# A change to a kernel

A Trainium2 kernel in raw Bass. Each change is traced through the code before it is run; then its result is given, and at the end why.

## The inputs

From the reference program:

~~~python
kernel_name = 'mk_hybrid_d1_jaxref_r8_807b40'
~~~

The reference program's inputs, by name, type and shape:

~~~text
L0_attn_a_x: float32 [2, 2048, 128]
L0_attn_a_w_qkv: float32 [128, 3072]
L0_attn_a_w_conv: float32 [16, 1, 13, 1]
L0_attn_a_w_fc: float32 [1024, 128]
L0_attn_a_b_fc: float32 [128]
L0_attn_b_W_attn: float32 [128, 384]
L0_attn_b_b_attn: float32 [384]
L0_attn_b_W_proj: float32 [128, 128]
L0_attn_b_b_proj: float32 [128]
L0_ffn_w_gate: float32 [352, 128]
L0_ffn_w_up: float32 [352, 128]
L0_ffn_w_down: float32 [128, 352]
~~~

## The kernel

This version passes the check below. Parts that the changes do not touch are left out, as marked.

~~~python
from contextlib import ExitStack
import concourse.bass as bass
from concourse import mybir
F32 = mybir.dt.float32
BF16 = mybir.dt.bfloat16
ALU = mybir.AluOpType
ACT = mybir.ActivationFunctionType
AX = mybir.AxisListType.X
P = 128
B, N = 2, 2048
NT = N // P
TILES = B * NT
H, DH, M = 16, 64, 32
SEG = N // M
HM = H * M
KW = 13
HALO = KW // 2
WO = 114
WI = WO + 2 * HALO
NW = 3
GRP = NW * WO
NG = -(-N // GRP)
NPAD = NG * GRP + 2 * HALO
HG = 4
U = HG * B
CH = H * DH // P
ITERS = 6
F = 352
FK = (P, P, F - 2 * P)
BLK = 16
PN = TILES // 2
QN = TILES // 4
FILL = 4
HB, D = 16, 8
QD = 4
QW = QD * P
RG = 4
HR = HB // RG
VW = D + HR * D
RND = 4194304.0
RND_MIN = RND * (1.0 + 2.0 ** -7)
GATE_BANK, X_BANK, T_BANK, OUT_BANK = 0, 7, 5, 5
FRONT_A, FRONT_B, SCORE_BANK, STATE_BANK, NUM_BANK = 7, 0, 1, 5, 6
ATT_FILL = {13: -4, 19: -3, 25: -2, 31: -1}
LIN_FILL = {27: -4, 28: -3, 29: -2, 31: -1}
TIE = 1.0 - 2.0 ** -23
SQ = (RND / 6.0) ** 0.5
def build(nc, x_d, wqkv_d, wqkvT_d, band_d, wfc_d, bfc_d, wattn_d, battn_d, wproj_d, bproj_d,
          wg_d, wu_d, wd_d, eye_d, scaled_eye_d, tri_d, blockmask_d, headones_d, rowhead_d, valid_d, centre_d, out_d):
    with ExitStack() as ctx:
        def sb(name, shape, dt=F32):
            return ctx.enter_context(nc.sbuf_tensor(name, shape, dt))
        class Signals(dict):
            def __missing__(self, name):
                self[name] = ctx.enter_context(nc.semaphore(name))
                return self[name]
        s = Signals()
        def need(eng, name, value):
            if not (isinstance(value, int) and value <= 0):
                eng.wait_ge(s[name], value)
        X = sb("X", [P, TILES, P])
# ... lines 62 to 69 left out
        def part(n):
            used[0] += n
            return arena[:, used[0] - n:used[0]]
        AT = arena[:, :].rearrange("p (g n) -> p g n", g=HG)
        XN = part(TILES * P).rearrange("p (t c) -> p t c", c=P)
# ... lines 75 to 79 left out
        XNT = xnt[:, :].rearrange("p (b n) -> p b n", b=B)
# ... lines 81 to 122 left out
        NWT = 6 * P + F
# ... lines 124 to 131 left out
        xblk = sb("xblk", [P, 3, QD * P // BLK])
        hblk = [sb("hblk0", [P, 3, 2 * F // BLK]), sb("hblk1", [P, 3, 2 * F // BLK])]
# ... lines 134 to 152 left out
        state, ynT = ([part(P) for _ in range(2)] for _ in range(2))
        qbd = [t[:, :].rearrange("p (h t) -> p h t", t=QW) for t in (wqkv, sb("qbd1", [P, HR * QW]))]
        vbd = [t[:, 0:QD * HB * VW].rearrange("p (k n) -> p k n", k=QD) for t in (early0, early1)]
        ps = ctx.enter_context(nc.psum_tensor("ps", [P, 8, 512], F32))
        psf = ps[:, :, :].rearrange("p a b -> p (a b)")
        def banks(k, n, width):
            return psf[:, k * 512:(k + n) * 512].rearrange("p (u n) -> p u n", n=width)
        def ffn_tiles(p, n):
            return p * TILES + n
        def ffn_pairs(p, n):
            return p * PN + n
        def ffn_quads(p, n):
            return p * QN + n
        def x_bank(q):
            return T_BANK if q > 0 else GATE_BANK
        def up_banks(r):
            return ps[:, 1 + 2 * (r % 2):3 + 2 * (r % 2), 0:F]
        def lin_states(n):
            return n - n // NT if n > 0 else 0
        block = ctx.enter_context(nc.Block())
        @block.sync
        def _(sp):
            xv = x_d.rearrange("b (t p) c -> p (b t) c", p=P)
            for q in range(TILES // QD):
                sp.dma_start(X[:, q * QD:(q + 1) * QD, :], xv[:, q * QD:(q + 1) * QD, :]).then_inc(s[f"x_loaded{q}"], 16)
            sp.wait_ge(s["wn_zeroed"], 1)
            for j, w in enumerate((wg_d, wu_d)):
                sp.dma_start(wn[:, 3 * j * P:(3 * j + 2) * P].rearrange("p (c n) -> p c n", n=P),
                             w[0:2 * P, :].rearrange("(c p) n -> p c n", p=P)).then_inc(s["ffn_loaded"], 16)
                sp.dma_start(wn[0:FK[2], (3 * j + 2) * P:(3 * j + 3) * P], w[2 * P:F, :]).then_inc(s["ffn_loaded"], 16)
            sp.dma_start(wn[:, 6 * P:NWT], wd_d).then_inc(s["ffn_loaded"], 16)
            for t, d in ((eye, eye_d), (kI, scaled_eye_d), (valid, valid_d), (tri, tri_d), (blockmask, blockmask_d),
# ... lines 185 to 194 left out
                sp.dma_start(bias_qk[:, k:k + 1], battn_d[k * P:(k + 1) * P].rearrange("(p a) -> p a", a=1)).then_inc(s["b_loaded"], 16)
            sp.dma_start(bias_v[:, :], battn_d[2 * P:3 * P].rearrange("(a n) -> a n", a=1).to_broadcast([P, P])).then_inc(s["b_loaded"], 16)
            sp.dma_start(wproj[:, :], wproj_d).then_inc(s["b_loaded"], 16)
            sp.dma_start(bproj[:, :], bproj_d.rearrange("(a n) -> a n", a=1).to_broadcast([P, P])).then_inc(s["b_loaded"], 16)
            ov = out_d.rearrange("b (t p) c -> p (b t) c", p=P)
            for k in range(QN):
                sp.wait_ge(s["f_x_done"], ffn_pairs(1, 2 * k + 2))
                sp.dma_start(ov[:, QD * k:QD * (k + 1), :], X[:, QD * k:QD * (k + 1), :]).then_inc(s["stored"], 16)
            sp.wait_ge(s["stored"], 16 * QN)
        @block.gpsimd
        def _(g):
            tt = nc.gpsimd.tensor_tensor
            def blocks(t):
                return t.rearrange("p (k j) -> p k j", j=BLK)
            def ffn(p):
                def scales(name, b, n):
                    g.wait_ge(s[name + "_absmax"], n)
                    nc.gpsimd.tensor_scalar(out=b[:, 2, :], in0=b[:, 0, :], scalar1=1.0 / 6.0, scalar2=1e-12, op0=ALU.mult,
                                            op1=ALU.max).then_inc(s[name + "_scale"], 1)
                def quantise_x(q):
                    n = ffn_quads(p, q)
                    g.wait_ge(s["fx_moved"], n + 1)
                    need(g, "fx_quant", n)
                    tt(out=xgrid, in0=xmoved, in1=xoff[:, :], op=ALU.subtract).then_inc(s["fx_grid"], 1)
                    g.wait_ge(s["fx_grid"], n + 1)
                    need(g, "fx_T", n)
                    tt(out=blocks(xquant.rearrange("p k c -> p (k c)")), in0=blocks(xgrid),
                       in1=xblk[:, 2, :].unsqueeze(2).broadcast_to([P, QD * P // BLK, BLK]), op=ALU.mult).then_inc(s["fx_quant"], 1)
                def quantise_h(r):
                    n, k = ffn_pairs(p, r), r % 2
                    g.wait_ge(s["fh_moved"], n + 1)
                    need(g, "fh_quant", n)
                    tt(out=hgrid, in0=hmoved[k], in1=hoff[k][:, :], op=ALU.subtract).then_inc(s["fh_grid"], 1)
                    g.wait_ge(s["fh_grid"], n + 1)
                    need(g, "fh_T", n - 1)
                    tt(out=blocks(hquant[k].rearrange("p k n -> p (k n)")), in0=blocks(hgrid),
                       in1=hblk[k][:, 2, :].unsqueeze(2).broadcast_to([P, 2 * F // BLK, BLK]), op=ALU.mult).then_inc(s["fh_quant"], 1)
                def residual(r):
                    g.wait_ge(s["f_down_copied"], ffn_pairs(p, r + 1))
                    tt(out=X[:, 2 * r:2 * r + 2, :], in0=X[:, 2 * r:2 * r + 2, :], in1=down[r % 2],
                       op=ALU.add).then_inc(s["f_x_done"], 1)
                def step(r):
                    q = (r + FILL) // 2
                    if r % 2 == 0 and q < QN:
                        need(g, "fx_quant", ffn_quads(p, q))
                        scales("fx", xblk, ffn_quads(p, q + 1))
                    if 0 <= r < PN:
                        need(g, "fh_quant", ffn_pairs(p, r - 1))
                        scales("fh", hblk[r % 2], ffn_pairs(p, r + 1))
                    if 0 <= r - 1 < PN:
                        quantise_h(r - 1)
                    if r % 2 and q < QN:
                        quantise_x(q)
                    if p == 0 and 0 <= r - 3 < PN:
                        residual(r - 3)
                    if p == 0 and r >= 6 and r % 2 == 0:
                        layernorm_moments(2, (r - 6) // 2)
                return step
            g.memset(wn, 0.0).then_inc(s["wn_zeroed"], 1)
            for b in range(B):
                g.memset(XNT[:, b, 0:HALO], 0.0)
                g.memset(XNT[:, b, HALO + N:NPAD], 0.0)
            for k, c in enumerate((1e-5, -0.5, -1.0, RND * 4.0 / 3.0)):
                g.memset(lnc[:, k:k + 1], c)
# ... lines 259 to 264 left out
            def layernorm_moments(p, q):
                g.wait_ge(s["stats_done"], p * TILES + (q + 1) * QD)
                tiles = slice(q * QD, (q + 1) * QD)
                def const(k):
                    return lnc[:, k:k + 1].broadcast_to([P, QD])
                steps = ((0, mv[:, tiles, 1], const(0), ALU.add), (1, ln[:, 0, tiles], const(1), ALU.pow),
                         (2, mv[:, tiles, 0], const(2), ALU.mult), (3, ln[:, 2, tiles], ln[:, 1, tiles], ALU.mult))
                for k, (o, i0, i1, op) in enumerate(steps):
                    if k in (1, 3):
                        g.wait_ge(s["moment_step"], p * TILES + q * QD + k)
                    tt(out=ln[:, o, tiles], in0=i0, in1=i1, op=op).then_inc(s["moment_step"], 1)
# ... lines 276 to 280 left out
            tt(out=blocks(wq), in0=blocks(wn), in1=blk[:, 2, :].unsqueeze(2).broadcast_to([P, NWT // BLK, BLK]),
               op=ALU.mult).then_inc(s["w_quant"], 1)
            g.wait_ge(s["a_loaded"], 16 * 5)
            g.wait_ge(s["consts_loaded"], 16 * 8)
# ... lines 285 to 293 left out
            def lin_norm(q):
                g.wait_ge(s["moment_step"], 2 * TILES + (q + 1) * QD)
                need(g, "lin_xT_done", q)
                for k in range(QD):
                    t = q * QD + k
                    last = nc.gpsimd.tensor_scalar(out=xb[:, k, :], in0=X[:, t, :], scalar1=rstd[:, t:t + 1],
                                                   scalar2=shift[:, t:t + 1], op0=ALU.mult, op1=ALU.add)
                last.then_inc(s["lin_xb_done"], 1)
                g.wait_ge(s["lin_xb_done"], q + 1)
                tt(out=X[:, q * QD:(q + 1) * QD, :], in0=X[:, q * QD:(q + 1) * QD, :],
                   in1=bproj[:, :].unsqueeze(1).broadcast_to([P, QD, P]), op=ALU.add).then_inc(s["lin_bias_added"], 1)
            def lin_cap(q, t, ready, done):
                g.wait_ge(s[ready], q + 1)
                nc.gpsimd.tensor_scalar(out=t, in0=t, scalar1=1.0, scalar2=0.0, op0=ALU.min, op1=ALU.max).then_inc(s[done], 1)
            def lin_qk(q):
                g.wait_ge(s["lin_kcum_done"], q + 1)
                need(g, "lin_den_done", q)
                tt(out=qk, in0=phq[q % 2], in1=kcum[q % 2], op=ALU.mult).then_inc(s["lin_qk_done"], 1)
            def lin_select(n):
                g.wait_ge(s["lin_raw_copied"], n + 1)
                need(g, "lin_num_done", n - 1)
                nc.gpsimd.affine_select(out=masked[n % 2][:, 8:16, :], in_=raw.rearrange("p (h t) -> p h t", t=P),
                                        pattern=[[0, 8], [1, P]], compare_op=ALU.is_ge, fill=0.0, base=0,
                                        channel_multiplier=-1).then_inc(s["lin_masked_pool"], 1)
# ... lines 318 to 356 left out
        def _(a):
            act = nc.scalar.activation
            def held(name, value):
                a.wait_ge(s[name], value)
                a.nop(nofuse=True)
# ... lines 362 to 397 left out
            def att3_exp(n, b):
                held("s3_max", n + 1)
                act(P3, psf[:, 0:N], ACT.Exp, bias=m3[:, 0, b:b + 1],
                    accum_out=m3[:, 1, b:b + 1]).then_inc(s["s3_exp"], 1)
            def att3_copies(n):
                for k in (1, 3):
                    held("p3T_done", 4 * n + k + 1)
                    act(P3T[:, 4 * k:4 * k + 4, :], banks(5, 1, P), ACT.Copy).then_inc(s["p3T_copied_act"], 1)
            def att3_value(n, b, hg):
                held("av_done", n + 1)
                held("s3_recip", n + 1)
                act(y3[:, bass.ds(2 * hg + b, 1), :], ps[:, 6, 0:P].unsqueeze(1), ACT.Copy,
                    scale=m3[:, 2, b:b + 1]).then_inc(s["y3_done"], 1)
            def stage_g3(hg):
                act(g3s[:, :, :], G3[:, :, bass.ds(hg * P, P)], ACT.Copy).then_inc(s["g3_staged"], 1)
# ... lines 413 to 432 left out
            def att1_stage(b, i):
                act(xw[:, :], xnt[:, bass.ds(i * GRP + b * NPAD, GRP + 2 * HALO)], ACT.Copy).then_inc(s["xw_staged"], 1)
            def att1_exp(n):
                for w in range(NW):
                    held("s1_shifted", NW * n + w + 1)
                    act(S1v[:, w, :], S1v[:, w, :], ACT.Exp).then_inc(s["s1_exp"], 1)
            def att1_copy(n):
                held("conv_done", n + 1)
                act(AT[:, :, bass.ds(n * GRP, GRP)], ps[:, 4:8, 0:GRP], ACT.Copy).then_inc(s["conv_copied"], 1)
# ... lines 442 to 455 left out
            def ffn(p):
                def normalise(q):
                    n = ffn_quads(p, q)
                    a.wait_ge(s["moment_step"], (p + p + 1) * TILES + (q + 1) * QD)
                    need(a, "fx_moved", n)
                    for k in range(QD):
                        t = q * QD + k
                        last = act(ps[:, X_BANK, k * P:(k + 1) * P], X[:, t, :], ACT.Identity, scale=rstd[:, t:t + 1],
                                   bias=shift[:, t:t + 1])
                    last.then_inc(s["fx_norm"], 1)
                def xT_copy(q):
                    n = ffn_quads(p, q)
                    a.wait_ge(s["fx_T"], n + 1)
                    need(a, "f_up", ffn_tiles(p, (q - 1) * QD))
                    act(xT[q % 2], ps[:, x_bank(q), :].rearrange("p (k c) -> p k c", k=QD), ACT.Copy).then_inc(s["fx_T_copied"], 1)
                def silu(t):
                    n = ffn_tiles(p, t)
                    a.wait_ge(s["f_gate"], n + 1)
                    need(a, "f_h", n - 1)
                    act(sil[t % 2], ps[:, GATE_BANK, 0:F], ACT.Silu).then_inc(s["f_silu"], 1)
                def hT_copy(r):
                    n = ffn_pairs(p, r)
                    need(a, "f_down", n - 1)
                    for k in range(2):
                        a.wait_ge(s["fh_T"], 2 * n + k + 1)
                        act(hT[r % 2][:, k, :, :], ps[:, T_BANK + k, 0:3 * P].rearrange("p (c n) -> p c n", c=3),
                            ACT.Copy).then_inc(s["fh_T_copied"], 1)
                def down_copy(r):
                    n = ffn_pairs(p, r)
                    a.wait_ge(s["f_down"], n + 1)
                    need(a, "f_x_done", n - 1)
                    act(down[r % 2], ps[:, T_BANK + 1, 0:2 * P].rearrange("p (k c) -> p k c", k=2), ACT.Copy).then_inc(s["f_down_copied"], 1)
                def offset_x(q):
                    n = ffn_quads(p, q)
                    a.wait_ge(s["fx_ratio"], n + 1)
                    need(a, "fx_grid", n)
                    act(xoff[:, :], ps[:, X_BANK, :], ACT.Abs, scale=RND).then_inc(s["fx_abs"], 1)
                def offset_h(r):
                    n = ffn_pairs(p, r)
                    a.wait_ge(s["fh_ratio"], n + 1)
                    need(a, "fh_grid", n - 1)
                    act(hoff[r % 2][:, :].rearrange("p (k n) -> p k n", k=2), up_banks(r), ACT.Abs, scale=RND).then_inc(s["fh_abs"], 1)
                def step(r):
                    q = (r + FILL) // 2
                    if r == -FILL:
                        normalise(0)
                    if 0 <= r - 2 < PN:
                        hT_copy(r - 2)
                    if 0 <= r + 1 < PN:
                        silu(2 * r + 2)
                    if 0 <= r - 2 < PN and p == 0:
                        down_copy(r - 2)
                    if r % 2 == 0 and 0 < q <= QN:
                        xT_copy(q - 1)
                    if 0 <= r + 1 < PN:
                        silu(2 * r + 3)
                    if 0 <= r < PN:
                        offset_h(r)
                    if r % 2 == 0 and q < QN:
                        offset_x(q)
                    if r % 2 and q + 1 < QN:
                        normalise(q + 1)
                return step
            step0, step1 = ffn(0), ffn(1)
            def lin_xbT(q):
                a.wait_ge(s["lin_xT_done"], q + 1)
                need(a, "lin_v_done", q)
                act(xbT, ps[:, FRONT_A, :], ACT.Copy).then_inc(s["lin_xbT_copied"], 1)
            def lin_exps(q):
                a.wait_ge(s["lin_q_done"], q + 1)
                need(a, "lin_phq_done", q)
                act(eq, ps[:, FRONT_B, :], ACT.Exp, bias=bias_qk[:, 0:1]).then_inc(s["lin_eq_done"], 1)
                a.wait_ge(s["lin_k_done"], q + 1)
                need(a, "lin_phk_done", q)
                act(ek, ps[:, FRONT_A, :], ACT.Exp, bias=bias_qk[:, 1:2]).then_inc(s["lin_ek_done"], 1)
            def lin_pk(q):
                a.wait_ge(s["lin_pkT_done"], q + 1)
                need(a, "lin_state_added", lin_states((q - 1) * QD))
                act(pk[q % 2], ps[:, FRONT_A, :].rearrange("p (k c) -> p k c", c=P), ACT.Copy).then_inc(s["lin_pk_copied"], 1)
            def lin_spread(q):
                a.wait_ge(s["lin_rden_done"], q + 1)
                need(a, "lin_rdenT_done", q)
                act(rdenB.rearrange("p (k h i) -> p k h i", k=QD, i=D), rden.unsqueeze(3).broadcast_to([P, QD, HB, D]),
                    ACT.Copy).then_inc(s["lin_rden_spread"], 1)
            def lin_raw(n):
                a.wait_ge(s["lin_s23_done"], n + 1)
                need(a, "lin_masked_pool", n)
                act(raw.rearrange("p (a n) -> p a n", a=2), ps[:, SCORE_BANK + 2:SCORE_BANK + 4, :], ACT.Copy).then_inc(s["lin_raw_copied"], 1)
            def lin_yT(n):
                a.wait_ge(s["lin_num_done"], n + 1)
                need(a, "lin_proj_done", n - 1)
                act(ynT[n % 2], ps[:, NUM_BANK, 0:P], ACT.Copy).then_inc(s["lin_yT_copied"], 1)
# ... lines 548 to 562 left out
            for n in range(TILES):
# ... lines 564 to 576 left out
                if n in LIN_FILL:
                    if LIN_FILL[n] == -FILL:
                        a.wait_ge(s["lin_qn_done"], QN)
                    step1(LIN_FILL[n])
            for r in range(PN + 3):
                step1(r)
        @block.vector
        def _(v):
            tt, ts, stt = nc.vector.tensor_tensor, nc.vector.tensor_scalar, nc.vector.scalar_tensor_tensor
            reduce, copy, recip = nc.vector.tensor_reduce, nc.vector.tensor_copy, nc.vector.reciprocal
            def tile_stats(p, t):
                nc.vector.bn_stats(out=stats[:, t, :], in_=X[:, t, :]).then_inc(s["stats_raw"], 1)
                v.wait_ge(s["stats_raw"], p * TILES + t + 1)
                nc.vector.bn_aggr(out=mv[:, t, :], in_=stats[:, t, :]).then_inc(s["stats_done"], 1)
            def normalise_quad(q):
                v.wait_ge(s["moment_step"], (q + 1) * QD)
                for t in range(q * QD, (q + 1) * QD):
                    ts(out=XN[:, t, :], in0=X[:, t, :], scalar1=rstd[:, t:t + 1], scalar2=shift[:, t:t + 1],
                       op0=ALU.mult, op1=ALU.add).then_inc(s["xn_done"], 1)
            for q in range(TILES // QD):
                v.wait_ge(s[f"x_loaded{q}"], 16)
# ... lines 598 to 603 left out
            def by_block(t):
                return t.rearrange("p (k j) -> p k j", j=BLK)
            reduce(out=blk[:, 0, :], in_=by_block(wn), axis=AX, op=ALU.max, apply_absolute_value=True).then_inc(s["w_chain"], 1)
            v.wait_ge(s["w_chain"], 1)
            ts(out=blk[:, 2, :], in0=blk[:, 0, :], scalar1=1.0 / 6.0, scalar2=1e-12, op0=ALU.mult,
               op1=ALU.max).then_inc(s["w_chain"], 1)
            v.wait_ge(s["w_chain"], 2)
            recip(out=blk[:, 1, :], in_=blk[:, 2, :]).then_inc(s["w_chain"], 1)
            v.wait_ge(s["w_chain"], 3)
            stt(out=by_block(kv), in0=by_block(wn), scalar=TIE, in1=blk[:, 1, :].unsqueeze(2).broadcast_to([P, NWT // BLK, BLK]),
                op0=ALU.mult, op1=ALU.mult).then_inc(s["w_chain"], 1)
            v.wait_ge(s["w_abs"], 1)
            ts(out=offset[:, :], in0=offset[:, :], scalar1=RND_MIN, scalar2=None, op0=ALU.max).then_inc(s["w_chain"], 1)
            v.wait_ge(s["w_chain"], 5)
            tt(out=prod, in0=kv, in1=offset[:, :], op=ALU.add).then_inc(s["w_chain"], 1)
            for b in range(B):
                v.wait_ge(s["xnT_copied"], NT // 4 * (b + 1))
                reduce(out=xl[:, b, :], in_=XNT[:, b, HALO:HALO + N].rearrange("p (m l) -> p m l", l=SEG),
                       axis=AX, op=ALU.add).then_inc(s["landmark_sums"], 1)
            v.wait_ge(s["sim2_done"], 1)
            for c in range(4):
# ... lines 625 to 627 left out
            v.wait_ge(s["sim2_copied"], 1)
            reduce(out=a2s[:, 0, :], in_=a2[:, :, :], axis=AX, op=ALU.max).then_inc(s["a2_chain"], 1)
            v.wait_ge(s["a2_chain"], 1)
            tt(out=a2[:, :, :], in0=a2[:, :, :], in1=a2s[:, 0, :].unsqueeze(2).broadcast_to([P, U, M]),
               op=ALU.subtract).then_inc(s["a2_shifted"], 1)
            v.wait_ge(s["a2_exp"], 1)
            reduce(out=a2s[:, 1, :], in_=a2[:, :, :], axis=AX, op=ALU.add).then_inc(s["a2_chain"], 1)
            v.wait_ge(s["a2_chain"], 2)
            recip(out=a2s[:, 2, :], in_=a2s[:, 1, :]).then_inc(s["a2_chain"], 1)
            v.wait_ge(s["a2_chain"], 3)
            tt(out=a2[:, :, :], in0=a2[:, :, :], in1=a2s[:, 2, :].unsqueeze(2).broadcast_to([P, U, M]),
               op=ALU.mult).then_inc(s["a2_chain"], 1)
            v.wait_ge(s["a2_chain"], 4)
            v.wait_ge(s["filled"], 1)
            for c in range(4):
                last = copy(out=a_bd[32 * c:32 * c + 32, :, 32 * c:32 * c + 32], in_=a2[32 * c:32 * c + 32, :, :])
            last.then_inc(s["abd_done"], 1)
            reduce(out=a2s[:, 3, :], in_=a2[:, :, :], axis=AX, op=ALU.add).then_inc(s["a2_chain"], 1)
            v.wait_ge(s["a2_chain"], 5)
            reduce(out=small[:, 0:1], in_=a2s[:, 3, :], axis=AX, op=ALU.max).then_inc(s["a2_chain"], 1)
            v.wait_ge(s["aT_copied"], 1)
            reduce(out=a2s[:, 4, :], in_=aT_bd, axis=AX, op=ALU.add).then_inc(s["a2_chain"], 1)
            v.wait_ge(s["a2_chain"], 7)
            reduce(out=small[:, 1:2], in_=a2s[:, 4, :], axis=AX, op=ALU.max).then_inc(s["sums_done"], 1)
            v.wait_ge(s["sums_rows_done"], 1)
            reduce(out=row[:, 0:2], in_=ps[0:1, 6, 0:2 * P].rearrange("p (k n) -> p k n", n=P), axis=AX,
                   op=ALU.max).then_inc(s["a2_chain"], 1)
            v.wait_ge(s["a2_chain"], 8)
            tt(out=row[:, 2:3], in0=row[:, 0:1], in1=row[:, 1:2], op=ALU.mult).then_inc(s["a2_chain"], 1)
            v.wait_ge(s["a2_chain"], 9)
            recip(out=row[:, 3:4], in_=row[:, 2:3]).then_inc(s["norm_done"], 1)
# ... lines 659 to 661 left out
            ts(out=z, in0=aT_bd, scalar1=small[:, 2:3], scalar2=None, op0=ALU.mult)
            ts(out=zT[:, :, :], in0=a_bd, scalar1=small[:, 2:3], scalar2=None, op0=ALU.mult).then_inc(s["z0_done"], 1)
            with v.Fori(0, ITERS) as i:
                for hf in range(2):
# ... lines 666 to 673 left out
                for hf in range(2):
                    v.wait_ge(s["zT_done"], 2 * i + hf + 1)
                    ts(out=zT[:, 4 * hf:4 * hf + 4, :], in0=banks(6 + hf, 1, P), scalar1=0.25, scalar2=None,
                       op0=ALU.mult).then_inc(s["zT_copied"], 1)
            def att3_max(n, b):
                v.wait_ge(s["s3_done"], n + 1)
                reduce(out=m3[:, 0, b:b + 1], in_=psf[:, 0:N], axis=AX, op=ALU.max, negate=True).then_inc(s["s3_max"], 1)
            def att3_copies(n, b):
                for k in (0, 2):
                    v.wait_ge(s["p3T_done"], 4 * n + k + 1)
                    ts(out=P3T[:, 4 * k:4 * k + 4, :], in0=banks(4, 1, P), scalar1=1.0, scalar2=None,
                       op0=ALU.mult).then_inc(s["p3T_copied_dve"], 1)
                v.wait_ge(s["s3_exp"], n + 1)
                recip(out=m3[:, 2, b:b + 1], in_=m3[:, 1, b:b + 1]).then_inc(s["s3_recip"], 1)
# ... lines 688 to 696 left out
            def att1(n, i):
                v.wait_ge(s["s1_done"], n + 1)
                reduce(out=r1[:, 0, :], in_=psf[0:WI, 0:NW * HM].rearrange("p (k m) -> p k m", m=M), axis=AX,
                       op=ALU.max).then_inc(s["s1_max"], 1)
                v.wait_ge(s["s1_max"], n + 1)
                def heads(t):
                    return t.rearrange("p (h m) -> p h m", m=M)
                def spread(k, w):
                    return r1[:, k, w * H:(w + 1) * H].unsqueeze(2).broadcast_to([WI, H, M])
# ... lines 706 to 715 left out
                tt(out=r1[:, 3, :].rearrange("p (w h) -> p w h", h=H),
                   in0=r1[:, 2, :].rearrange("p (w h) -> p w h", h=H),
                   in1=valid[:, bass.ds(i * NW, NW)].unsqueeze(2).broadcast_to([WI, NW, H]),
                   op=ALU.mult).then_inc(s["s1_scale"], 1)
                v.wait_ge(s["s1_scale"], n + 1)
                need(v, "conv_done", n)
                for w in range(NW):
                    tt(out=heads(A1v[:, w, :]), in0=heads(S1v[:, w, :]), in1=spread(3, w),
                       op=ALU.mult).then_inc(s["a1_done"], 1)
            for b in range(B):
                att1(b * NG, 0)
                with v.Fori(1, NG) as i:
                    att1(i + b * NG, i)
            def att_out(n):
                v.wait_ge(s["att_out_done"], n + 1)
                tt(out=X[:, n, :], in0=ps[:, OUT_BANK + n % 2, 0:P], in1=X[:, n, :], op=ALU.add).then_inc(s["att_x_done"], 1)
            def ffn(p):
                def pair(t):
                    return t.rearrange("p (k n) -> p k n", k=2)
                def blocks(t):
                    return t.rearrange("p k (b j) -> p k b j", j=BLK)
                def inverse(name, b, n):
                    v.wait_ge(s[name + "_scale"], n + 1)
                    recip(out=b[:, 1, :], in_=b[:, 2, :]).then_inc(s[name + "_inverse"], 1)
                def x_blocks():
                    return ps[:, X_BANK:X_BANK + 1, :]
                def absmax_x(q):
                    n = ffn_quads(p, q)
                    v.wait_ge(s["fx_norm"], n + 1)
                    reduce(out=xblk[:, 0, :].unsqueeze(1), in_=blocks(x_blocks()), axis=AX, op=ALU.max,
                           apply_absolute_value=True).then_inc(s["fx_absmax"], 1)
                def ratio_x(q):
                    n = ffn_quads(p, q)
                    inverse("fx", xblk, n)
                    v.wait_ge(s["fx_inverse"], n + 1)
                    stt(out=blocks(x_blocks()), in0=blocks(x_blocks()), scalar=TIE,
                        in1=xblk[:, 1, :].unsqueeze(1).unsqueeze(3).broadcast_to([P, 1, QD * P // BLK, BLK]), op0=ALU.mult,
                        op1=ALU.mult).then_inc(s["fx_ratio"], 1)
                def clamp(name, off, n):
                    v.wait_ge(s[name + "_abs"], n + 1)
                    ts(out=off[:, :], in0=off[:, :], scalar1=RND_MIN, scalar2=None, op0=ALU.max).then_inc(s[name + "_offset"], 1)
                def move_x(q):
                    n = ffn_quads(p, q)
                    clamp("fx", xoff, n)
                    v.wait_ge(s["fx_offset"], n + 1)
                    need(v, "fx_grid", n)
                    tt(out=xmoved, in0=ps[:, X_BANK, :], in1=xoff[:, :], op=ALU.add).then_inc(s["fx_moved"], 1)
                def gated(t):
                    n = ffn_tiles(p, t)
                    v.wait_ge(s["f_silu"], n + 1)
                    v.wait_ge(s["f_up"], n + 1)
                    up = up_banks(t // 2)[:, t % 2, :]
                    tt(out=up, in0=up, in1=sil[t % 2], op=ALU.mult).then_inc(s["f_h"], 1)
                def absmax_h(r):
                    v.wait_ge(s["f_h"], ffn_tiles(p, 2 * r + 2))
                    reduce(out=pair(hblk[r % 2][:, 0, :]), in_=blocks(up_banks(r)), axis=AX, op=ALU.max,
                           apply_absolute_value=True).then_inc(s["fh_absmax"], 1)
                def ratio_h(r):
                    n = ffn_pairs(p, r)
                    v.wait_ge(s["fh_inverse"], n + 1)
                    stt(out=blocks(up_banks(r)), in0=blocks(up_banks(r)), scalar=TIE,
                        in1=pair(hblk[r % 2][:, 1, :]).unsqueeze(3).broadcast_to([P, 2, F // BLK, BLK]), op0=ALU.mult,
                        op1=ALU.mult).then_inc(s["fh_ratio"], 1)
                def move_h(r):
                    n = ffn_pairs(p, r)
                    clamp("fh", hoff[r % 2], n)
                    v.wait_ge(s["fh_offset"], n + 1)
                    need(v, "fh_grid", n - 1)
                    tt(out=pair(hmoved[r % 2]), in0=up_banks(r), in1=pair(hoff[r % 2][:, :]), op=ALU.add).then_inc(s["fh_moved"], 1)
                def residual(r):
                    v.wait_ge(s["f_down"], ffn_pairs(p, r + 1))
                    tt(out=X[:, 2 * r:2 * r + 2, :], in0=ps[:, T_BANK + 1, 0:2 * P].rearrange("p (k c) -> p k c", k=2),
                       in1=X[:, 2 * r:2 * r + 2, :], op=ALU.add).then_inc(s["f_x_done"], 1)
                def step(r):
                    q = (r + FILL) // 2
                    if 0 <= r < PN:
                        gated(2 * r)
                        gated(2 * r + 1)
                        absmax_h(r)
                    if r % 2 == 0 and q < QN:
                        absmax_x(q)
                    if r % 2 and q < QN:
                        move_x(q)
                    if p == 1 and 0 <= r - 2 < PN:
                        residual(r - 2)
                    if 0 <= r < PN:
                        inverse("fh", hblk[r % 2], ffn_pairs(p, r))
                        ratio_h(r)
                    if r % 2 == 0 and q < QN:
                        ratio_x(q)
                    if p == 0 and 0 <= r - 4 < PN:
                        v.wait_ge(s["f_x_done"], ffn_pairs(p, r - 3))
                        tile_stats(2, 2 * r - 8)
                        tile_stats(2, 2 * r - 7)
                    if 0 <= r < PN:
                        move_h(r)
                return step
            step0, step1 = ffn(0), ffn(1)
            def lin_phi(q):
                v.wait_ge(s["lin_eq_capped"], q + 1)
                need(v, "lin_qk_done", q - 1)
                stt(out=phq[q % 2], in0=ps[:, FRONT_B, :], scalar=bias_qk[:, 2:3], in1=eq, op0=ALU.add,
                    op1=ALU.max).then_inc(s["lin_phq_done"], 1)
                v.wait_ge(s["lin_ek_capped"], q + 1)
                need(v, "lin_s23_done", (q - 1) * QD)
                stt(out=phk[q % 2], in0=ps[:, FRONT_A, :], scalar=bias_qk[:, 3:4], in1=ek, op0=ALU.add,
                    op1=ALU.max).then_inc(s["lin_phk_done"], 1)
            def lin_scan(q):
                v.wait_ge(s["lin_phk_done"], q + 1)
                need(v, "lin_qk_done", q - 1)
                fresh = q % (NT // QD) == 0
                if not fresh:
                    v.wait_ge(s["lin_kcum_done"], q)
                nc.vector.tensor_tensor_scan(out=kcum[q % 2], data0=one[:, 0:1].broadcast_to([P, QW]), data1=phk[q % 2],
                                             initial=0.0 if fresh else kcum[1 - q % 2][:, QW - 1:QW], op0=ALU.mult,
                                             op1=ALU.add).then_inc(s["lin_kcum_done"], 1)
            def lin_v(q):
                v.wait_ge(s["lin_v_done"], q + 1)
                need(v, "lin_num_done", (q - 1) * QD)
                need(v, "lin_state_added", lin_states((q - 1) * QD))
                tt(out=vbd[q % 2].rearrange("p k (h w) -> p k h w", w=VW)[:, :, :, 0:D],
                   in0=ps[:, FRONT_B, :].rearrange("p (k h j) -> p k h j", k=QD, j=D),
                   in1=bias_v[:, :].rearrange("p (h j) -> p h j", j=D).unsqueeze(1).broadcast_to([P, QD, HB, D]),
                   op=ALU.add).then_inc(s["lin_v_copied"], 1)
            def lin_den(q):
                v.wait_ge(s["lin_den_done"], q + 1)
                ts(out=den, in0=ps[:, FRONT_B, 0:QD * HB].rearrange("p (k h) -> p k h", h=HB), scalar1=1e-6, scalar2=None,
                   op0=ALU.add).then_inc(s["lin_den_copied"], 1)
                v.wait_ge(s["lin_den_copied"], q + 1)
                need(v, "lin_rden_spread", q)
                recip(out=rden, in_=den).then_inc(s["lin_rden_done"], 1)
            def lin_qbd(q):
                v.wait_ge(s["lin_rdenT_done"], q + 1)
                need(v, "lin_num_done", (q - 1) * QD)
                tt(out=qn[q % 2], in0=ps[:, FRONT_A, :], in1=phq[q % 2], op=ALU.mult).then_inc(s["lin_qn_done"], 1)
                v.wait_ge(s["lin_qn_done"], q + 1)
                for h in range(HR):
                    last = ts(out=qbd[q % 2][:, h, :], in0=qn[q % 2], scalar1=rowhead[:, h:h + 1], scalar2=None, op0=ALU.mult)
                last.then_inc(s["lin_qbd_done"], 1)
            def lin_mask(n):
                v.wait_ge(s["lin_s01_done"], n + 1)
                need(v, "lin_num_done", n - 1)
                tt(out=masked[n % 2][:, 0:8, :], in0=psf[:, SCORE_BANK * QW:(SCORE_BANK + 2) * QW].rearrange("p (h t) -> p h t", t=P),
                   in1=tri[:, :].unsqueeze(1).broadcast_to([P, 8, P]), op=ALU.mult).then_inc(s["lin_masked_dve"], 1)
            def lin_state(n):
                v.wait_ge(s["lin_state_added"], lin_states(n + 1))
                need(v, "lin_num_done", n)
                tt(out=state[(n + 1) % 2], in0=ps[:, STATE_BANK, 0:P], in1=blockmask[:, :], op=ALU.mult).then_inc(s["lin_state_copied"], 1)
            def lin_out(n):
                v.wait_ge(s["lin_proj_done"], n + 1)
                v.wait_ge(s["lin_bias_added"], n // QD + 1)
                tt(out=X[:, n, :], in0=ps[:, NUM_BANK, 0:P], in1=X[:, n, :], op=ALU.add).then_inc(s["lin_x_done"], 1)
            def lin_stats(n):
                v.wait_ge(s["lin_x_done"], n + 1)
                tile_stats(3, n)
            v.wait_ge(s["b_loaded"], 16 * 6)
            v.wait_ge(s["vbd_zeroed"], 2)
            ts(out=bias_qk[:, 2:4], in0=bias_qk[:, 0:2], scalar1=1.0, scalar2=None, op0=ALU.add).then_inc(s["lin_bias_qk"], 1)
            v.wait_ge(s["lin_bias_qk"], 1)
            v.wait_ge(s["bfc_added"], 1)
# ... lines 876 to 922 left out
        def _(pe):
# ... lines 924 to 981 left out
            def product(bank, lhsT, rhs, hf, name):
                for u in range(4):
                    last = mm(banks(bank + hf, 1, P)[:, u, :], lhsT[:, 4 * hf + u, :], rhs[:, 4 * hf + u, :],
                              start=True, stop=True)
                last.then_inc(s[name], 1)
# ... lines 987 to 1005 left out
            def att3_scores(n, b, hg):
                pe.wait_ge(s["g3_staged"], hg + 1)
                for k in range(4):
                    last = mm(ps[:, k, :], g3s[:, b, :], XNT[:, b, HALO + 512 * k:HALO + 512 * (k + 1)], start=True, stop=True)
                last.then_inc(s["s3_done"], 1)
            def att3_transposes(n):
                pe.wait_ge(s["s3_exp"], n + 1)
                for k in range(4):
                    need(pe, "p3T_copied_act" if k % 2 else "p3T_copied_dve", 2 * n + k // 2)
                    for t in range(4):
                        last = tp(banks(4 + k % 2, 1, P)[:, t, :], P3[:, (4 * k + t) * P:(4 * k + t + 1) * P], eye[:, :])
                    last.then_inc(s["p3T_done"], 1)
            def att3_values(n, b):
                pe.wait_ge(s["p3T_copied_dve"], 2 * n + 2)
                pe.wait_ge(s["p3T_copied_act"], 2 * n + 2)
                need(pe, "y3_done", n)
                for t in range(NT):
                    last = mm(ps[:, 6, 0:P], P3T[:, t, :], XN[:, b * NT + t, :], start=(t == 0), stop=(t == NT - 1))
                last.then_inc(s["av_done"], 1)
            def att3_pair(n, hg, last=False):
                att3_transposes(n)
                att3_scores(n + 1, 1, hg)
                att3_values(n, 0)
                att3_transposes(n + 1)
                if not last:
                    att3_scores(n + 2, 0, hg + 1)
                att3_values(n + 1, 1)
# ... lines 1033 to 1054 left out
            def att1_scores(n, b):
                pe.wait_ge(s["xw_staged"], n + 1)
                need(pe, "s1_shifted", NW * n)
                for w in range(NW):
                    last = mm(ps[0:WI, w, :], xw[:, w * WO:w * WO + WI], G1[:, b, :], start=True, stop=True)
                last.then_inc(s["s1_done"], 1)
            def att1_conv(n):
                pe.wait_ge(s["a1_done"], NW * n + NW)
                need(pe, "conv_copied", n)
                for w in range(NW):
                    for g in range(HG):
                        for c in range(4):
                            h = 4 * g + c
                            last = mm(ps[32 * c:32 * c + 32, 4 + g, w * WO:(w + 1) * WO], A1v[:, w, h * M:(h + 1) * M],
                                      band[:, h, :], start=True, stop=True)
                last.then_inc(s["conv_done"], 1)
# ... lines 1071 to 1079 left out
            def att_out(n):
                b, t = divmod(n, NT)
                need(pe, "att_x_done", n - 1)
                for g in range(HG):
                    last = mm(ps[:, OUT_BANK + n % 2, 0:P], AT[:, g, b * NG * GRP + t * P:b * NG * GRP + (t + 1) * P], W3[:, B * g + b, :],
                              start=(g == 0), stop=(g == HG - 1))
                last.then_inc(s["att_out_done"], 1)
            def ffn(p):
                def x_transposes(q, r):
                    n = ffn_quads(p, q)
                    pe.wait_ge(s["fx_quant"], n + 1)
                    need(pe, "fh_T_copied", 2 * ffn_pairs(p, min(max(r - 1, 0), PN)))
                    for k in range(QD):
                        last = tp(ps[:, x_bank(q), k * P:(k + 1) * P], xquant[:, k, :], eye[:, :])
                    last.then_inc(s["fx_T"], 1)
                def gate_up(t):
                    n, r = ffn_tiles(p, t), t // 2
                    pe.wait_ge(s["fx_T_copied"], ffn_quads(p, t // QD + 1))
                    need(pe, "f_silu", n)
                    x = xT[t // QD % 2][:, t % QD, :]
                    mm(ps[:, GATE_BANK, 0:F], x, wguT[:, 0:F], start=True, stop=True).then_inc(s["f_gate"], 1)
                    need(pe, "fh_moved", ffn_pairs(p, max(r - 1, 0)))
                    mm(up_banks(r)[:, t % 2, :], x, wguT[:, F:2 * F], start=True, stop=True).then_inc(s["f_up"], 1)
                def h_transposes(r):
                    n = ffn_pairs(p, r)
                    pe.wait_ge(s["fh_quant"], n + 1)
                    need(pe, "fx_T_copied", ffn_quads(p, min((r + 5) // 2, QN)))
                    need(pe, "fh_T_copied", 2 * n)
                    for k in range(2):
                        if k == 1:
                            need(pe, "f_x_done" if p else "f_down_copied", n)
                        for c in range(3):
                            last = tp(ps[0:FK[c], T_BANK + k, c * P:(c + 1) * P], hquant[r % 2][:, k, c * P:c * P + FK[c]], eye[:, :])
                        last.then_inc(s["fh_T"], 1)
                def down_mms(r):
                    n = ffn_pairs(p, r)
                    pe.wait_ge(s["fh_T_copied"], 2 * n + 2)
                    for k in range(2):
                        for c in range(3):
                            last = mm(ps[:, T_BANK + 1, k * P:(k + 1) * P], hT[r % 2][0:FK[c], k, c, :], wdT[0:FK[c], c, :],
                                      start=(c == 0), stop=(c == 2))
                    last.then_inc(s["f_down"], 1)
                def step(r):
                    q = (r + FILL) // 2
                    if 0 <= r + 1 < PN:
                        gate_up(2 * r + 2)
                    if 0 <= r - 2 < PN:
                        down_mms(r - 2)
                    if r % 2 == 0 and 0 < q <= QN:
                        x_transposes(q - 1, r)
                    if 0 <= r + 1 < PN:
                        gate_up(2 * r + 3)
                    if 0 <= r - 1 < PN:
                        h_transposes(r - 1)
                return step
            step0, step1 = ffn(0), ffn(1)
            def lin_transposes(q):
                pe.wait_ge(s["lin_xb_done"], q + 1)
                need(pe, "lin_qn_done", q)
                for k in range(QD):
                    last = tp(ps[:, FRONT_A, k * P:(k + 1) * P], xb[:, k, :], eye[:, :])
                last.then_inc(s["lin_xT_done"], 1)
            def lin_qk_mms(q):
                pe.wait_ge(s["lin_xbT_copied"], q + 1)
                need(pe, "lin_den_copied", q)
                mm(ps[:, FRONT_B, :], wattn[:, 0:P], xbT, start=True, stop=True).then_inc(s["lin_q_done"], 1)
                mm(ps[:, FRONT_A, :], wattn[:, P:2 * P], xbT, start=True, stop=True).then_inc(s["lin_k_done"], 1)
            def lin_v_mms(q):
                pe.wait_ge(s["lin_phq_done"], q + 1)
                for k in range(QD):
                    last = mm(ps[:, FRONT_B, k * P:(k + 1) * P], xbT[:, k * P:(k + 1) * P], wattn[:, 2 * P:3 * P], start=True, stop=True)
                last.then_inc(s["lin_v_done"], 1)
                pe.wait_ge(s["lin_phk_done"], q + 1)
                for k in range(QD):
                    last = tp(ps[:, FRONT_A, k * P:(k + 1) * P], phk[q % 2][:, k * P:(k + 1) * P], eye[:, :])
                last.then_inc(s["lin_pkT_done"], 1)
            def lin_den_mms(q):
                pe.wait_ge(s["lin_qk_done"], q + 1)
                pe.wait_ge(s["lin_v_copied"], q + 1)
                for k in range(QD):
                    last = mm(ps[:, FRONT_B, k * HB:(k + 1) * HB], qk[:, k * P:(k + 1) * P], headones[:, :], start=True, stop=True)
                last.then_inc(s["lin_den_done"], 1)
            def lin_rdenT(q):
                pe.wait_ge(s["lin_rden_spread"], q + 1)
                pe.wait_ge(s["lin_pk_copied"], q + 1)
                for k in range(QD):
                    last = tp(ps[:, FRONT_A, k * P:(k + 1) * P], rdenB[:, k * P:(k + 1) * P], eye[:, :])
                last.then_inc(s["lin_rdenT_done"], 1)
            def lin_scores(n):
                q, k = divmod(n, QD)
                pe.wait_ge(s["lin_qbd_done"], q + 1)
                need(pe, "lin_masked_dve", n)
                for r in range(RG):
                    if r == 2:
                        need(pe, "lin_raw_copied", n)
                    last = mm(ps[:, SCORE_BANK + r, :].rearrange("p (h t) -> p h t", t=P), phk[q % 2][32 * r:32 * r + 32, k * P:(k + 1) * P],
                              qbd[q % 2][32 * r:32 * r + 32, :, k * P:(k + 1) * P], start=True, stop=True)
                    if r == 1:
                        last.then_inc(s["lin_s01_done"], 1)
                last.then_inc(s["lin_s23_done"], 1)
# ... lines 1180 to 1195 left out
            def lin_state_mm(n):
                q, k = divmod(n, QD)
                pe.wait_ge(s["lin_pk_copied"], q + 1)
                need(pe, "lin_state_copied", lin_states(n))
                mm(ps[:, STATE_BANK, 0:P], pk[q % 2][:, k, :], vbd[q % 2][:, k, :].rearrange("p (h w) -> p h w", w=VW)[:, :, 0:D],
                   start=n % NT == 0, stop=True, skip_group_check=True).then_inc(s["lin_state_added"], 1)
            def lin_proj(n):
                pe.wait_ge(s["lin_yT_copied"], n + 1)
                mm(ps[:, NUM_BANK, 0:P], ynT[n % 2], wproj[:, :], start=True, stop=True).then_inc(s["lin_proj_done"], 1)
# ... lines 1205 to 1210 left out
            for r in range(PN + 3):
# ... lines 1212 to 1214 left out
                if r == 13:
                    pe.wait_ge(s["fx_moved"], ffn_quads(0, QN))
                    lin_transposes(0)
                if r == 14:
# ... lines 1219 to 1224 left out
                if r == 17:
                    lin_rdenT(0)
            pe.wait_ge(s["fh_moved"], ffn_pairs(0, PN))
            lin_scores(0)
            lin_transposes(1)
            pe.wait_ge(s["f_down_copied"], PN)
            for n in range(TILES):
                q, phase = (n + 1) // QD + 1, (n + 1) % QD
# ... lines 1233 to 1255 left out
_OUT = (B, N, P)
def kernel(**inputs):
# ... lines 1258 to 1271 left out
    rowhead = np.tile(np.kron(np.eye(HR), np.ones((D, 1))), (RG, 1))
# ... lines 1273 to 1284 left out
    args = {f"{k}_d": nc.dram_tensor(f"in_{k}", a.shape, mybir.dt.from_np(a.dtype), kind="ExternalInput").ap()
            for k, a in arrays.items()}
    out = nc.dram_tensor("out", _OUT, F32, kind="ExternalOutput").ap()
# ... lines 1288 to 1291 left out
~~~

## The check

Each version is built for the chip and then run in the instruction-level simulator with its race detector on. The run must end, and the outputs must be finite and agree with the reference within bounds. A version can fail by a data race, a semaphore race, a deadlock, NaN or inf, wrong values, a read of memory that it has not written, or a refusal by the build. The simulator fills memory that was never written with NaN and refuses most reads of bytes that still belong to an earlier tile.

## Change 1, to the kernel above

~~~diff
--- before.py
+++ after.py
@@ -165,8 +165,8 @@
             return p * QN + n
         def x_bank(q):
             return T_BANK if q > 0 else GATE_BANK
-        def up_banks(r):
-            return ps[:, 1 + 2 * (r % 2):3 + 2 * (r % 2), 0:F]
+        def up_banks(r, start=0, width=F):
+            return ps[:, 1 + 2 * (r % 2):3 + 2 * (r % 2), start:start + width]
         def lin_states(n):
             return n - n // NT if n > 0 else 0
         block = ctx.enter_context(nc.Block())
@@ -207,10 +207,6 @@
             def blocks(t):
                 return t.rearrange("p (k j) -> p k j", j=BLK)
             def ffn(p):
-                def scales(name, b, n):
-                    g.wait_ge(s[name + "_absmax"], n)
-                    nc.gpsimd.tensor_scalar(out=b[:, 2, :], in0=b[:, 0, :], scalar1=1.0 / 6.0, scalar2=1e-12, op0=ALU.mult,
-                                            op1=ALU.max).then_inc(s[name + "_scale"], 1)
                 def quantise_x(q):
                     n = ffn_quads(p, q)
                     g.wait_ge(s["fx_moved"], n + 1)
@@ -235,12 +231,6 @@
                        op=ALU.add).then_inc(s["f_x_done"], 1)
                 def step(r):
                     q = (r + FILL) // 2
-                    if r % 2 == 0 and q < QN:
-                        need(g, "fx_quant", ffn_quads(p, q))
-                        scales("fx", xblk, ffn_quads(p, q + 1))
-                    if 0 <= r < PN:
-                        need(g, "fh_quant", ffn_pairs(p, r - 1))
-                        scales("fh", hblk[r % 2], ffn_pairs(p, r + 1))
                     if 0 <= r - 1 < PN:
                         quantise_h(r - 1)
                     if r % 2 and q < QN:
@@ -734,19 +724,28 @@
                     return t.rearrange("p (k n) -> p k n", k=2)
                 def blocks(t):
                     return t.rearrange("p k (b j) -> p k b j", j=BLK)
-                def inverse(name, b, n):
+                def inverse(name, b, largest, n, free):
+                    v.wait_ge(s[name + "_absmax"], n + 1)
+                    need(v, name + "_quant", free)
+                    ts(out=b[:, 2, :], in0=largest, scalar1=1.0 / 6.0, scalar2=1e-12, op0=ALU.mult,
+                       op1=ALU.max).then_inc(s[name + "_scale"], 1)
                     v.wait_ge(s[name + "_scale"], n + 1)
                     recip(out=b[:, 1, :], in_=b[:, 2, :]).then_inc(s[name + "_inverse"], 1)
+                def largest_x(q):
+                    r = 2 * q - FILL
+                    return up_banks(r, F, QD * P // BLK)[:, 1, :] if r >= 0 else xblk[:, 0, :]
+                def largest_h(r):
+                    return up_banks(r, F, 2 * F // BLK)[:, 0, :]
                 def x_blocks():
                     return ps[:, X_BANK:X_BANK + 1, :]
                 def absmax_x(q):
                     n = ffn_quads(p, q)
                     v.wait_ge(s["fx_norm"], n + 1)
-                    reduce(out=xblk[:, 0, :].unsqueeze(1), in_=blocks(x_blocks()), axis=AX, op=ALU.max,
+                    reduce(out=largest_x(q).unsqueeze(1), in_=blocks(x_blocks()), axis=AX, op=ALU.max,
                            apply_absolute_value=True).then_inc(s["fx_absmax"], 1)
                 def ratio_x(q):
                     n = ffn_quads(p, q)
-                    inverse("fx", xblk, n)
+                    inverse("fx", xblk, largest_x(q), n, n)
                     v.wait_ge(s["fx_inverse"], n + 1)
                     stt(out=blocks(x_blocks()), in0=blocks(x_blocks()), scalar=TIE,
                         in1=xblk[:, 1, :].unsqueeze(1).unsqueeze(3).broadcast_to([P, 1, QD * P // BLK, BLK]), op0=ALU.mult,
@@ -768,7 +767,7 @@
                     tt(out=up, in0=up, in1=sil[t % 2], op=ALU.mult).then_inc(s["f_h"], 1)
                 def absmax_h(r):
                     v.wait_ge(s["f_h"], ffn_tiles(p, 2 * r + 2))
-                    reduce(out=pair(hblk[r % 2][:, 0, :]), in_=blocks(up_banks(r)), axis=AX, op=ALU.max,
+                    reduce(out=pair(largest_h(r)), in_=blocks(up_banks(r)), axis=AX, op=ALU.max,
                            apply_absolute_value=True).then_inc(s["fh_absmax"], 1)
                 def ratio_h(r):
                     n = ffn_pairs(p, r)
@@ -790,6 +789,9 @@
                     q = (r + FILL) // 2
                     if 0 <= r < PN:
                         gated(2 * r)
+                    if 0 <= r - 1 < PN:
+                        move_h(r - 1)
+                    if 0 <= r < PN:
                         gated(2 * r + 1)
                         absmax_h(r)
                     if r % 2 == 0 and q < QN:
@@ -799,7 +801,7 @@
                     if p == 1 and 0 <= r - 2 < PN:
                         residual(r - 2)
                     if 0 <= r < PN:
-                        inverse("fh", hblk[r % 2], ffn_pairs(p, r))
+                        inverse("fh", hblk[r % 2], largest_h(r), ffn_pairs(p, r), ffn_pairs(p, r - 1))
                         ratio_h(r)
                     if r % 2 == 0 and q < QN:
                         ratio_x(q)
@@ -807,8 +809,6 @@
                         v.wait_ge(s["f_x_done"], ffn_pairs(p, r - 3))
                         tile_stats(2, 2 * r - 8)
                         tile_stats(2, 2 * r - 7)
-                    if 0 <= r < PN:
-                        move_h(r)
                 return step
             step0, step1 = ffn(0), ffn(1)
             def lin_phi(q):
@@ -1121,10 +1121,10 @@
                     last.then_inc(s["f_down"], 1)
                 def step(r):
                     q = (r + FILL) // 2
+                    if 0 <= r - 2 < PN:
+                        down_mms(r - 2)
                     if 0 <= r + 1 < PN:
                         gate_up(2 * r + 2)
-                    if 0 <= r - 2 < PN:
-                        down_mms(r - 2)
                     if r % 2 == 0 and 0 < q <= QN:
                         x_transposes(q - 1, r)
                     if 0 <= r + 1 < PN:
~~~

### Trace

1. The diff, hunk by hunk.
- `up_banks(r, start, width)` gains a column window. Default 0..351; new users ask for columns from F=352.
- GpSimd `scales` and its two calls in `step` go. With them go the waits on `fx_absmax`/`fh_absmax` and the `need`s on `fx_quant`/`fh_quant`.
- Vector `inverse` takes over that work: wait for `_absmax`, need `_quant`, `ts` into `b[:, 2, :]`, then the reciprocal.
- `largest_x(q)`: second bank of the pair for r = 2q-4 when r >= 0, else `xblk[:, 0, :]`. `largest_h(r)`: first bank of the pair.
- `absmax_x` and `absmax_h` write there.
- Vector `move_h(r)` moves from the end of step r into step r+1, after `gated(2r+2)`.
- PE `down_mms(r-2)` moves ahead of `gate_up(2r+2)`.

2. Shapes and space. `largest_x` has QD*P//BLK = 32 columns, 352..383. `largest_h` has 2*352//16 = 44 columns, 352..395. Both end below 512. `pair(largest_h(r))` is [P,2,22] against `blocks(up_banks(r))` [P,2,22,16]; `largest_x(q).unsqueeze(1)` is [P,1,32] against [P,1,32,16]. The reduce writes fp32 to PSUM, a 4-byte dtype, and the `ts` has one PSUM input. All legal for Vector.

3. Are the new columns written before they are read? `inverse` waits for `_absmax` at n+1, and `fx_absmax`/`fh_absmax` come from the reduces that write those columns earlier in the same step. For q=0 and q=1, r is -4 and -2, so `xblk[:, 0, :]` serves as both target and source. The PE `start=True` matmuls clear bits and leave unwritten data alone. No unwritten read.

4. Does GpSimd still see the scales in time? `quantise_x` reads `xblk[:, 2, :]` after `g.wait_ge(s["fx_moved"], n + 1)`. On Vector the chain is `ts` -> `fx_scale` wait -> reciprocal -> `fx_inverse` wait -> ratio -> ACT `fx_abs` -> clamp -> move. The scale has completed before `fx_moved`. The h chain is the same. Overwrites: `need(v, "fx_quant", n)` covers the single xblk. For h, `free` is `ffn_pairs(p, r - 1)`, so quantise_h(r-2), the previous reader of hblk[r%2], has finished. Closed.

5. Does PE overwrite the pair too early? For r=4, pair 4 uses banks 1 and 2, and the next writer is pair 6. Its `gate_up(12)` runs at PE step 5 and needs `fh_moved` at 5, which is move_h(4). That now sits in Vector step 5, after every step 4 access, the bank 2 read in `ratio_x(4)` included. For the last pair, `pe.wait_ge(s["fh_moved"], ffn_pairs(0, PN))` stands ahead of `lin_scores(0)`. The PE side is ordered.

6. Does the later `move_h` close a cycle? Take r=5.
- Vector runs gated(10), then move_h(4), then gated(11).
- gated(10) needs up(10), from PE step 4, which needs `fh_moved` 4, that is move_h(3), from Vector step 4.
- move_h(4) needs offset_h(4), at ACT step 4, behind silu(10) and silu(11). silu(11) needs `f_h` 10, from Vector step 4, and gate(11), from PE step 4.
- PE step 5's up(12) then needs move_h(4), which does not wait for PE step 5.
- GpSimd step 5 starts with quantise_h(4), which that move feeds; PE h_transposes(4) ends PE step 5.
At r=0 there is no move. At r=16, move_h(15) still runs, provided the Vector loop reaches r=16; residual(15) at step 17 in pass 1 needs it longer anyway. No cycle shows. The Vector loop where linear work interleaves with the steps is left out, so its placement stays open.

7. `down_mms` moved up: it waits for `fh_T_copied` at 2n+2 with n = r-2. That comes from hT_copy(r-2), at the head of ACT step r, whose transposes belong to PE step r-1. ACT step r-1 ends with work fed by Vector step r-1 and earlier PE steps. In pass 1 the bank 6 residual read is covered by `f_x_done` ahead of the k=1 transposes. No wait points forward.

8. Does another engine touch the new PSUM columns' banks at the same time? ACT's `offset_h(r)` reads `up_banks(r)`, both banks, once `fh_ratio` reaches n+1. Vector at even r runs:
~~~
ratio_h(r)          -> fh_ratio
ratio_x(q): inverse("fx", xblk, largest_x(q), n, n)
~~~
For r=0, q=2, `largest_x(2)` is `up_banks(0, 352, 32)[:, 1, :]`, bank 2. The `ts` of that inverse reads bank 2 on all 128 partitions. It waits on `fx_absmax` 3, met earlier in the step by Vector itself, and on `fx_quant` 2. ACT's `offset_h(0)` waits on `fh_ratio` 1 and reads banks 1 and 2, columns 0..351.

9. Does anything order those two? The `ts` follows ratio_h(0) in Vector order without waiting for `fh_abs`; that wait is in `clamp`, inside move_h(0), now in step 1. ACT waits for no `fx_scale` ahead of offset_h. ACT's preceding silu(3) needs only `f_h` 3 or so and the gate matmul. So `fh_ratio` releases ACT just when Vector's next instruction reads the same bank. The same holds at r = 2, 4, 6, 8 and 10, in both passes.

10. Does it count? The columns differ and both are reads, so no byte is raced. The Trainium skill's PSUM page nevertheless states that every pairing of two different engines on one bank and quadrant collides, ScalarE read with VectorE read included, also at disjoint columns. In the old code that `ts` read SBUF `xblk` on GpSimd, so no such pair existed: ratio_x touched only bank 7. This is a bank conflict that nothing orders.

11. absmax_x at r=0 writes bank 2 before `fh_ratio` lets ACT into the pair. The `largest_h` read comes before `fh_ratio`, so ACT is not yet in bank 1. Both are clear.

12. Weighing. The values and semaphore counts hold, and no deadlock shows in the printed lines. The one fault found is the unordered pair in bank 2, Vector's `ts` on `largest_x` against ACT's `offset_h`, first met at step 0 of pass 0. The remaining doubt is whether the detector reports two reads at disjoint columns of one bank. The forecast is a PSUM bank conflict, with a pass as the main alternative.

Verdict before the run: it fails with a data race (chance of passing: 42 in 100).

### Result

The version failed with a data race.

~~~text
PsumBankConflict: PSUM bank conflict (core 0): Activation READ(ps) and the earlier DVE READ(ps) both use PSUM bank 2, partitions 0-31, and nothing orders them: the earlier instruction is DVE instruction #468 and engine Activation is only synchronized with DVE instructions through #467.
Prior Instruction I-2861 : DVE TensorScalarPtr wait:S[fx_quant]>=2 out=[dt.float32@xblk_set+64:[[96, 128], [1, 32]]] in=[dt.float32@ps_set+1376:[[4096, 128], [1, 32]], 0.16666666666666666, 0.000000000001] op0=AluOpType.mult reverse0=False op1=AluOpType.max reverse1=False apply_transpose=False is_tensor_scalar_addr=False is_scalar_tensor_tensor=False is_tensor_tensor_scan=False negate_second_output=False  update:S[fx_scale]++1
Current Instruction I-1259 : ACT Activation wait:S[fh_ratio]>=1 out=[dt.bfloat16@hoff0_set:[[704, 128], [1, 704]]] in=[dt.float32@ps_set+512:[[4096, 128], [512, 2], [1, 352]], 0, 4194304, 0] func=ActivationFunctionType.Abs  update:S[fh_abs]++1
~~~

## Trying a fix

Steps 8 and 9 found this fault: DVE #468 is the `fx_scale` `ts` of `ratio_x(2)`, reading bank 2; ACT's `offset_h(0)` is ordered only through #467, `ratio_h(0)`. Issuing the `fx` inverse ahead of `ratio_h` lets `fh_ratio` cover it and keeps the PSUM maxima.

~~~diff
--- before.py
+++ after.py
@@ -746,5 +746,4 @@
                 def ratio_x(q):
                     n = ffn_quads(p, q)
-                    inverse("fx", xblk, largest_x(q), n, n)
                     v.wait_ge(s["fx_inverse"], n + 1)
                     stt(out=blocks(x_blocks()), in0=blocks(x_blocks()), scalar=TIE,
@@ -801,4 +800,6 @@
                     if p == 1 and 0 <= r - 2 < PN:
                         residual(r - 2)
+                    if r % 2 == 0 and q < QN:
+                        inverse("fx", xblk, largest_x(q), ffn_quads(p, q), ffn_quads(p, q))
                     if 0 <= r < PN:
                         inverse("fh", hblk[r % 2], largest_h(r), ffn_pairs(p, r), ffn_pairs(p, r - 1))
~~~

Both bank reads of the maxima now precede `ratio_h(r)`, so ACT's wait on `fh_ratio` orders them. The earlier `fx_quant` wait needs only `quantise_x(q - 1)`, fed by Vector step r - 1, so it closes no cycle. Counts and space are unchanged. The remaining risk is a second fault hidden by the first, likely where left-out linear work meets the later `move_h`; a pass is clearly the likelier outcome. Chance of passing: 86 in 100.

The patched version passed the check.

In the passing run the check reported no unordered pair, and the earlier `fx_quant` wait closed no cycle; the patched version was not run on a chip. The patch cures the fault and keeps the maxima in PSUM. It adds some order: `ratio_h(r)` now also follows the `fx_quant` wait and the `fx` reciprocal, which reads no PSUM. The forecast's risk around linear work guessed at left-out lines.

## Why change 1 failed

The deciding rule comes from the Trainium skill's PSUM page: two engines that access one bank and quadrant at the same time collide, reads against reads and disjoint columns included. Before the change, Vector did not return to the pair's banks after `ratio_h` until `move_h` had waited for `fh_abs`.

On a chip. By the skill page, a chip whose two reads overlap raises `PSUM_COLLISION` and mostly returns wrong data; not run.

The trace in hindsight. The trace's forecast was right. Steps 8 to 10 decided it.

Step 9 has a small false number: "silu(3) needs only `f_h` 3 or so"; `need(a, "f_h", n - 1)` with n = 3 gives 2. The conclusion is unchanged. Its list ending at r = 10 is right, since QN is 8.

Step 12's doubt is settled: the checker does report two reads at disjoint columns. Step 6 left the Vector interleaving with the linear work open, as those lines are left out; the patched version passed with that placement, so the check found no second fault there.

To carry over. When scratch values are parked in spare columns of a PSUM bank, check each later access to them against the semaphore that lets another engine into that bank, since on trn2 even two reads of different columns collide when they overlap in time. Order those accesses before the instruction that raises the semaphore, or after a wait for the other engine's access to complete.
